# A change to a kernel

A Trainium2 kernel in Tile for eight cores. Each change is traced through the code before it is run; then its result is given, and at the end why.

## The inputs

From the reference program:

~~~python
kernel_name = 'mk_flamingo_gated_d1_seqx_r4_5b9086'
~~~

The reference program's inputs, by name, type and shape, before any split over the cores:

~~~text
x: bfloat16 [4, 512, 256]
ctx_1024: bfloat16 [4, 512, 256]
g_xattn: bfloat16 [1]
g_ffn: bfloat16 [1]
L0_xattn_Wq: bfloat16 [256, 256]
L0_xattn_bq: bfloat16 [256]
L0_xattn_Wk: bfloat16 [256, 256]
L0_xattn_bk: bfloat16 [256]
L0_xattn_Wv: bfloat16 [256, 256]
L0_xattn_bv: bfloat16 [256]
L0_xattn_Wo: bfloat16 [256, 256]
L0_xattn_bo: bfloat16 [256]
L0_ffn_q_node_w: bfloat16 [15, 256]
L0_ffn_q_node_b: bfloat16 [15]
L0_ffn_q_w1: bfloat16 [16, 256, 64]
L0_ffn_q_b1: bfloat16 [16, 64]
L0_ffn_q_w2: bfloat16 [16, 64, 256]
L0_ffn_q_b2: bfloat16 [16, 256]
L0_ffn_k_node_w: bfloat16 [15, 256]
L0_ffn_k_node_b: bfloat16 [15]
L0_ffn_k_w1: bfloat16 [16, 256, 64]
L0_ffn_k_b1: bfloat16 [16, 64]
L0_ffn_k_w2: bfloat16 [16, 64, 256]
L0_ffn_k_b2: bfloat16 [16, 256]
L0_ffn_v_node_w: bfloat16 [15, 256]
L0_ffn_v_node_b: bfloat16 [15]
L0_ffn_v_w1: bfloat16 [16, 256, 64]
L0_ffn_v_b1: bfloat16 [16, 64]
L0_ffn_v_w2: bfloat16 [16, 64, 256]
L0_ffn_v_b2: bfloat16 [16, 256]
~~~

## The kernel

This version passes the check below.

~~~python
from contextlib import ExitStack
import ml_dtypes
import numpy as np
import concourse.bass as bass
from concourse import mybir
from concourse.kernels.custom_comms.operand import DstId, get_peer_info, remote_transfer
from concourse.libnrt import PhysicalAddress, logical_to_physical_core_id
F32 = mybir.dt.float32
F16 = mybir.dt.float16
BF = mybir.dt.bfloat16
ACT = mybir.ActivationFunctionType
ALU = mybir.AluOpType
AX = mybir.AxisListType
BIG = 2.0**100
SHIFT = -16 * float(np.log(2.0))
NODE_POS = {"k": 0, "v": 32, "q": 64}
def input_shard_spec():
    b = ("core_a", "core_b")
    return {"x": (b, None, None), "ctx_1024": (b, None, None)}
def _tree_matrix():
    rows = np.zeros((16, 16), np.float32)
    for leaf in range(16):
        node = leaf + 15
        rights = 0
        while node > 0:
            parent = (node - 1) // 2
            right = node == 2 * parent + 2
            rows[parent, leaf] = 1.0 if right else -1.0
            rights += int(right)
            node = parent
        rows[15, leaf] = -rights
    return rows
def kernel(tc, ins, outs):
    nc = tc.nc
    out = outs[0]
    PE, V, S, G, SP = nc.tensor, nc.vector, nc.scalar, nc.gpsimd, nc.sync
    tree = _tree_matrix()
    bf = ml_dtypes.bfloat16
    def u16(m):
        return np.ascontiguousarray(m).view(np.uint16).reshape(128, -1)
    rm = np.zeros((128, 2), np.float32)
    for h in range(8):
        rm[16 * h : 16 * h + 16, h % 2] = 1.0
    c1 = np.concatenate([u16(np.eye(128).astype(bf)), u16(np.eye(128, dtype=np.float16)), u16(rm)], axis=1)
    c_1 = nc.inline_tensor(c1.view(bf), name="c_1")
    pl = np.zeros((128, 96), np.float16)
    nb = np.zeros((128, 2), bf)
    pm = np.zeros((96, 1024), bf)
    for n in NODE_POS.values():
        pl[n : n + 16, n : n + 16] = tree
        pl[n + 15, n + 16] = 1.0
        nb[n + 15] = 1.0
        pm[n : n + 16] = np.repeat(np.eye(16), 64, axis=1) * -BIG
    future = [np.arange(128)[:, None] > 2 * np.arange(64)[None, :] + p for p in range(2)]
    fm = (np.concatenate(future, axis=1) * -BIG).astype(bf)
    c2 = np.concatenate([u16(fm), u16(pl), u16(nb), u16(np.eye(128, dtype=np.float32))], axis=1)
    c_2 = nc.inline_tensor(c2.view(bf), name="c_2")
    c_pm = nc.inline_tensor(pm, name="c_pm")
    mk = np.zeros((2, 128, 256), np.float32)
    for p in range(2):
        mk[p] = np.where(np.arange(256)[None, :] <= 2 * np.arange(128)[:, None] + p, 0.0, -1e30)
    c_mask = nc.inline_tensor(mk, name="c_mask")
    with (
        tc.sbuf_pool(name="w", bufs=1) as W,
        tc.sbuf_pool(name="wk", bufs=2) as WK,
        tc.psum_pool(name="ps", bufs=3) as PS,
        tc.psum_pool(name="po", bufs=1) as PO,
    ):
        idle = W.tile([128, 512], BF, name="idle")
        warm = W.tile([128, 2], F32, name="warm")
        V.memset(warm[:], 0.0)
        V.memset(idle[:], 0.0)
        obank = PO.tile([128, 512], F32, name="obank")
        o_acc = obank[:, 0:272].rearrange("p (h d) -> p h d", h=16)
        V.memset(obank[:, 272:512], 0.0)
        par = V.snap(V.partition_id() % 2)
        kvpeer = W.tile([128, 2, 2, 256], F16, name="kvpeer")
        every = W.tile([128, 2, 8, 256], BF, name="every")
        def sb(shape, dt, name, src=None):
            t = W.tile(shape, dt, name=name)
            if src is not None:
                SP.dma_start(out=t[:], in_=src)
            return t
        wraw = {}
        def loadw(n, eng=SP):
            wraw[n] = W.tile([128, 2, 256], BF, name=n + "_raw")
            eng.dma_start(out=wraw[n][:], in_=ins["L0_xattn_" + n].rearrange("(t p) d -> p t d", p=128))
        S.activation(warm[:, 0:1], warm[:, 1:2], ACT.Exp)
        x2 = W.tile([128, 2, 512], BF, name="x2")
        S.dma_start(out=x2[:], in_=ins["x"][0].rearrange("(t q two) d -> q t (two d)", t=2, two=2))
        cs1 = sb([128, 260], BF, "cs1", c_1[:, :])
        idbf = cs1[:, 0:128]
        id16 = cs1[:, 128:256].bitcast(F16)
        rowm = cs1[:, 256:260].bitcast(F32)
        loadw("Wk")
        ctx_sb = W.tile([128, 4, 256], BF, name="ctx_sb")
        cv = ins["ctx_1024"][0].rearrange("(t p) d -> p t d", p=128)
        SP.dma_start(out=ctx_sb[:, 0:2], in_=cv[:, 0:2])
        loadw("Wq", S)
        bcb = W.tile([128, 4], BF, name="bcb")
        G.dma_start(out=bcb[:, 0:2], in_=ins["L0_xattn_bq"].rearrange("(t p) -> p t", p=128))
        G.dma_start(out=bcb[:, 2:4], in_=ins["L0_xattn_bk"].rearrange("(t p) -> p t", p=128))
        cs2 = sb([128, 482], BF, "cs2", c_2[:, :])
        pleaf = cs2[0:96, 128:224].bitcast(F16)
        nbc = cs2[0:96, 224:225]
        id32 = cs2[:, 226:482].bitcast(F32)
        loadw("Wv")
        SP.dma_start(out=ctx_sb[:, 2:4], in_=cv[:, 2:4])
        x_sb = W.tile([128, 2, 256], BF, name="x_sb")
        future = W.tile([128, 64], BF, name="future")
        nw_raw = W.tile([96, 256], BF, name="nw_raw")
        V.memset(nw_raw[:], 0.0)
        b2_s = W.tile([96, 3, 256], BF, name="b2_s")
        V.memset(b2_s[:], 0.0)
        V.memset(every[:, 0], 0.0)
        V.memset(every[:, 1, 0:4], 0.0)
        for r in range(4, 8, 2):
            S.copy(every[:, 1, r : r + 2], idle.rearrange("p (r d) -> p r d", r=2))
        w1, w2, w1raw = {}, {}, {}
        def load1(n):
            w1raw[n] = sb([128, 16, 128], BF, "w1r" + n, ins[f"L0_ffn_{n}_w1"].rearrange("l (p e) h -> p l (e h)", e=2))
            w1[n] = W.tile([128, 2, 16, 64], BF, name="w1" + n)
        def load2(n):
            w2[n] = sb([128, 8, 256], BF, "w2" + n, ins[f"L0_ffn_{n}_w2"].rearrange("(m l) h o -> (l h) m o", l=2))
        def loadb(i, n):
            o = NODE_POS[n]
            SP.dma_start(out=pm_s[o + 16 : o + 17, :], in_=ins[f"L0_ffn_{n}_b1"].rearrange("l h -> (l h)").unsqueeze(0))
            SP.dma_start(out=b2_s[o : o + 16, i, :], in_=ins[f"L0_ffn_{n}_b2"][:, :])
        bvb = sb([128, 256], BF, "bvb", ins["L0_xattn_bv"][:].unsqueeze(0).to_broadcast([128, 256]))
        gg = W.tile([128, 2], BF, name="gg")
        SP.dma_start(out=gg[:, 0:1], in_=ins["g_xattn"][:].unsqueeze(0).to_broadcast([128, 1]))
        loadw("Wo")
        bob = sb([128, 256], BF, "bob", ins["L0_xattn_bo"][:].unsqueeze(0).to_broadcast([128, 256]))
        load1("k")
        for n, o in NODE_POS.items():
            SP.dma_start(out=nw_raw[o : o + 15, :], in_=ins[f"L0_ffn_{n}_node_w"][:, :])
        load2("k")
        for n, o in NODE_POS.items():
            SP.dma_start(out=nbc[o : o + 15, :], in_=ins[f"L0_ffn_{n}_node_b"][:].unsqueeze(1))
        load1("v")
        pm_s = sb([96, 1024], BF, "pm_s", c_pm[:, :])
        loadb(0, "k")
        load2("v")
        loadb(1, "v")
        load1("q")
        load2("q")
        loadb(2, "q")
        SP.dma_start(out=gg[:, 1:2], in_=ins["g_ffn"][:].unsqueeze(0).to_broadcast([128, 1]))
        phalf = W.tile([128, 1], F32, name="phalf")
        G.memset(phalf[:], -0.5)
        shift = W.tile([128, 1], F32, name="shift")
        G.memset(shift[:], SHIFT)
        PT = [W.tile([128, 2 * t + 2, 16, 128], BF, name=f"PT{t}") for t in range(2)]
        for t in range(2):
            G.memset(PT[t][:, 2 * t + 1, :, 0:64], 0.0)
        V16 = W.tile([128, 4, 16, 17], F16, name="V16")
        nsel = W.tile([96, 2, 3, 128], F16, name="nsel")
        def ps(dt=F32, n=512):
            return PS.tile([128, n], dt, tag="m", name="m")
        def fill(n, w=128):
            for _ in range(n):
                PE.matmul(obank[:, 272 : 272 + w], lhsT=idle[:, 0:128], rhs=idle[:, 0:w], start=False, stop=True, skip_group_check=True)
        wT = {}
        def transw(n, copy):
            p = ps(BF, 1024)
            for dc in range(2):
                for oc in range(2):
                    PE.transpose(p[:, dc * 256 + oc * 128 : dc * 256 + (oc + 1) * 128], wraw[n][:, oc, dc * 128 : (dc + 1) * 128], idbf[:])
            wT[n] = W.tile([128, 2, 256], BF, name=n + "_T")
            copy(wT[n][:], p[:, 0:512].rearrange("p (a b) -> p a b", a=2))
        def layernorm(src, dst, t):
            st = WK.tile([128, 6], F32, name="st")
            ag = WK.tile([128, 2], F32, name="ag")
            rs = WK.tile([128, 1], F32, name="rs")
            V.bn_stats(st[:], src[:, t, :])
            V.bn_aggr(ag[:], st[:])
            V.tensor_scalar(rs[:], ag[:, 1:2], 1e-5, None, op0=ALU.add)
            G.tensor_tensor(rs[:], rs[:], phalf[:], op=ALU.pow)
            V.tensor_scalar(dst[:, t, :], src[:, t, :], ag[:, 0:1], rs[:, 0:1], op0=ALU.subtract, op1=ALU.mult)
        xn = W.tile([128, 2, 256], F16, name="xn")
        xst = W.tile([128, 2, 6], F32, name="xst")
        xag = W.tile([128, 2, 2], F32, name="xag")
        xrs = W.tile([128, 2], F32, name="xrs")
        bcol = W.tile([128, 4], F32, name="bcol")
        bqm = W.tile([128, 2, 2], F32, name="bqm")
        xnT = W.tile([128, 2, 256], F16, name="xnT")
        Q32 = W.tile([128, 2, 2, 256], F16, name="Q32")
        ctxT = W.tile([128, 2, 512], BF, name="ctxT")
        KT = W.tile([128, 2, 512], F16, name="KT")
        tg = W.tile([128, 2], F32, name="tg")
        xb = W.tile([128, 2, 256], F32, name="xb")
        tgbo = W.tile([128, 256], F32, name="tgbo")
        nbn = W.tile([96, 1], F32, name="nbn")
        def arrange(n, half):
            ls = slice(8 * half, 8 * half + 8)
            G.tensor_copy(w1[n][:, :, ls], w1raw[n][:, ls].rearrange("p l (e h) -> p e l h", e=2))
        def x_stats(t):
            V.bn_stats(xst[:, t], x2[:, t, bass.ds(par * 256, 256)])
            V.bn_aggr(xag[:, t], xst[:, t])
        def x_scale(t):
            V.tensor_scalar(xrs[:, t : t + 1], xag[:, t, 1:2], 1e-5, None, op0=ALU.add)
            G.tensor_tensor(xrs[:, t : t + 1], xrs[:, t : t + 1], phalf[:], op=ALU.pow)
        def x_norm(t):
            x_stats(t)
            x_scale(t)
        def x_apply(t):
            xt = x2[:, t, bass.ds(par * 256, 256)]
            V.tensor_scalar(xn[:, t, :], xt, xag[:, t, 0:1], xrs[:, t : t + 1], op0=ALU.subtract, op1=ALU.mult)
        def ctx_transpose(half):
            hs = slice(half * 256, half * 256 + 256)
            p = ps(BF, 1024)
            for dc in range(2):
                for t in range(2):
                    PE.transpose(p[:, dc * 256 + t * 128 : dc * 256 + (t + 1) * 128], ctx_sb[:, 2 * half + t, dc * 128 : (dc + 1) * 128], idbf[:])
            V.tensor_copy(ctxT[:, :, hs], p[:, 0:512].rearrange("p (a b) -> p a b", a=2))
        def keys(half, gs=(0, 1)):
            hs = slice(half * 256, half * 256 + 256)
            for g in gs:
                p = ps()
                for dc in range(2):
                    PE.matmul(p[:, 0:256], lhsT=wT["Wk"][:, dc, g * 128 : (g + 1) * 128], rhs=ctxT[:, dc, hs], start=dc == 0, stop=dc == 1)
                if half or g:
                    V.tensor_scalar(KT[:, g, hs], p[:, 0:256], bcol[:, 2 + g : 3 + g], None, op0=ALU.add)
                else:
                    S.activation(KT[:, g, hs], p[:, 0:256], ACT.Identity, bias=bcol[:, 2 + g : 3 + g])
        def qtrans(t):
            ts = slice(t * 128, (t + 1) * 128)
            p = ps(F16, 1024)
            for dc in range(2):
                PE.transpose(p[:, dc * 128 : (dc + 1) * 128], xn[:, t, dc * 128 : (dc + 1) * 128], id16[:])
            V.tensor_copy(xnT[:, :, ts], p[:, 0:256].rearrange("p (a b) -> p a b", a=2))
        def queries(t, g, on_act=False):
            ts = slice(t * 128, (t + 1) * 128)
            p = ps()
            for dc in range(2):
                PE.matmul(p[:, 0:128], lhsT=wT["Wq"][:, dc, g * 128 : (g + 1) * 128], rhs=xnT[:, dc, ts], start=dc == 0, stop=dc == 1)
            for hh in range(2):
                if on_act:
                    S.activation(Q32[:, g, hh, ts], p[:, 0:128], ACT.Identity, bias=bqm[:, hh, g : g + 1], scale=rowm[:, hh : hh + 1])
                else:
                    V.tensor_scalar(Q32[:, g, hh, ts], p[:, 0:128], bcol[:, g : g + 1], rowm[:, hh : hh + 1], op0=ALU.add, op1=ALU.mult)
        def vals(kbs):
            for kb in kbs:
                p = ps()
                for dc in range(2):
                    PE.matmul(p[:, 0:256], lhsT=ctxT[:, dc, kb * 128 : (kb + 1) * 128], rhs=wT["Wv"][:, dc, :], start=dc == 0, stop=dc == 1)
                V.tensor_tensor(V16[:, kb, :, 0:16], p[:, 0:256].rearrange("p (h d) -> p h d", h=16), bvb[:].rearrange("p (h d) -> p h d", h=16), op=ALU.add)
        idx = {"k": 0, "v": 1, "q": 2}
        O16 = W.tile([128, 2, 256], F16, name="O16")
        x1 = W.tile([128, 2, 256], F32, name="x1")
        z = W.tile([128, 2, 256], F32, name="z")
        zh = W.tile([128, 2, 2, 128], F16, name="zh")
        zl = W.tile([128, 2, 2, 128], F16, name="zl")
        sel = W.tile([96, 2, 128], F16, name="sel")
        nwT = W.tile([128, 2, 96], BF, name="nwT")
        def node_weights():
            p = ps(BF, 1024)
            nwv = nw_raw.rearrange("n (p e) -> n e p", e=2)
            for e in range(2):
                PE.transpose(p[:, e * 96 : (e + 1) * 96], nwv[:, e, :], idbf[0:96, 0:96])
            V.tensor_copy(nwT[:], p[:, 0:192].rearrange("p (a b) -> p a b", a=2))
        def heads(j):
            r, g, hh = j // 4, j // 2 % 2, j % 2
            return 8 * g + 2 * r + hh
        def score(t, kb, a, ST):
            q0 = 128 * t if kb < 2 * t + 1 else 128 * t + 64
            w = 128 * (t + 1) - q0
            diag = kb >= 2 * t
            s = ST.tile([128, 1024], F32, tag="st", name="st")
            for g in range(2):
                for i in range(2):
                    r = 2 * a + i
                    rs = slice(32 * r, 32 * r + 32)
                    c0 = i * 512 + g * 2 * w
                    PE.matmul(s[:, c0 : c0 + 2 * w], lhsT=KT[rs, g, kb * 128 : (kb + 1) * 128], rhs=Q32[rs, g, :, q0 : q0 + w], start=g == 0 or not diag, stop=not diag, skip_group_check=diag)
            halves = s.rearrange("p (i x) -> p i x", i=2)[:, :, 0 : 4 * w].rearrange("p i (h q) -> p i h q", h=4)
            for i in range(2 if diag else 0):
                PE.matmul(halves[:, i, :, 0:64], lhsT=idbf[:], rhs=future[:].unsqueeze(1).to_broadcast([128, 4, 64]), start=False, stop=True, skip_group_check=True)
            dst = PT[t][:, kb, 8 * a : 8 * a + 8, 128 - w : 128]
            S.activation(dst.rearrange("p (i h) q -> p i h q", i=2), halves, ACT.Exp, bias=shift[:, 0:1], scale=0.25)
        rcs = W.tile([128, 2, 16], F32, name="rcs")
        def normalize(t, o):
            V.reciprocal(rcs[:, t], o[:, :, 16])
            V.tensor_tensor(O16[:, t, :].rearrange("p (h d) -> p h d", h=16), o[:, :, 0:16], rcs[:, t].unsqueeze(2).to_broadcast([128, 16, 16]), op=ALU.mult)
        flag = W.tile([1, 1], mybir.dt.int32, name="flag")
        def guard():
            ge = WK.tile([128, 32], F32, name="ge")
            rv = rcs.rearrange("p t h -> p (t h)")
            V.tensor_scalar(ge[:], rv, 2.0**-110, None, op0=ALU.is_ge)
            V.scalar_tensor_tensor(ge[:], rv, 2.0**100, ge[:], op0=ALU.is_le, op1=ALU.mult)
            ok = WK.tile([128, 2], F32, name="ok")
            G.memset(ok[:, 1:2], 1.0)
            V.tensor_reduce(ok[:, 0:1], ge[:], axis=AX.X, op=ALU.min)
            yield
            p = ps()
            PE.matmul(p[0:1, 0:1], lhsT=ok[:, 0:1], rhs=ok[:, 1:2], start=True, stop=True)
            V.tensor_copy(flag[:], p[0:1, 0:1])
            yield
        def attend_with_max():
            masks = W.tile([128, 2, 256], F32, name="masks")
            S.dma_start(out=masks[:], in_=c_mask.rearrange("two q k -> q two k"))
            mask = W.tile([128, 256], F32, name="mask")
            V.tensor_copy(mask[:], masks[:, bass.ds(par, 1)].rearrange("q o k -> q (o k)"))
            quad = W.tile([128, 4], F32, name="quad")
            V.memset(quad[:], 0.0)
            for r in range(4):
                V.memset(quad[32 * r : 32 * r + 32, r : r + 1], 1.0)
            with tc.For_i(0, 16) as h:
                g, r, hh = h // 8, h % 8 // 2, h % 2
                qh = WK.tile([128, 256], F16, name="qh")
                qv = Q32.rearrange("p g h q -> p (g h) q")
                V.tensor_copy(qh[:], qv[:, bass.ds(g * 2 + hh, 1)].rearrange("p o q -> p (o q)"))
                m = WK.tile([128, 1], F32, name="mh")
                V.tensor_copy(m[:], quad[:, bass.ds(r, 1)])
                V.tensor_scalar(qh[:], qh[:], m[:, 0:1], None, op0=ALU.mult)
                kh = WK.tile([128, 512], F16, name="kh")
                V.tensor_copy(kh[:], KT[:, bass.ds(g, 1)].rearrange("p o k -> p (o k)"))
                vh = WK.tile([128, 4, 17], F16, name="vh")
                V.tensor_copy(vh[:], V16[:, :, bass.ds(h, 1)].rearrange("p k o d -> p k (o d)"))
                for t in range(2):
                    nk = 256 * (t + 1)
                    p = ps()
                    PE.matmul(p[:, 0:nk], lhsT=qh[:, t * 128 : (t + 1) * 128], rhs=kh[:, 0:nk], start=True, stop=True)
                    s = WK.tile([128, 512], F32, name="s")
                    if t:
                        V.tensor_copy(s[:, 0:256], p[:, 0:256])
                    V.tensor_tensor(s[:, nk - 256 : nk], p[:, nk - 256 : nk], mask[:], op=ALU.add)
                    mx = WK.tile([128, 1], F32, name="mx")
                    V.tensor_reduce(mx[:], s[:, 0:nk], axis=AX.X, op=ALU.max, negate=True)
                    nmx = WK.tile([128, 1], F32, name="nmx")
                    V.tensor_scalar(nmx[:], mx[:], 0.25, None, op0=ALU.mult)
                    P = WK.tile([128, 512], F16, name="P")
                    S.activation(P[:, 0:nk], s[:, 0:nk], ACT.Exp, bias=nmx[:, 0:1], scale=0.25)
                    pt = ps(F16, 1024)
                    for kb in range(nk // 128):
                        PE.transpose(pt[:, kb * 128 : (kb + 1) * 128], P[:, kb * 128 : (kb + 1) * 128], id16[:])
                    Pt = WK.tile([128, 512], F16, name="Pt")
                    S.copy(Pt[:, 0:nk], pt[:, 0:nk])
                    o = o_acc
                    for kb in range(nk // 128):
                        PE.matmul(o[:, 0, :], lhsT=Pt[:, kb * 128 : (kb + 1) * 128], rhs=vh[:, kb, :], start=kb == 0, stop=kb == nk // 128 - 1)
                    rc = WK.tile([128, 1], F32, name="rc")
                    V.reciprocal(rc[:], o[:, 0, 16:17])
                    V.tensor_scalar(O16[:, t, bass.ds(h * 16, 16)], o[:, 0, 0:16], rc[:, 0:1], None, op0=ALU.mult)
        def values(t, order):
            o = o_acc
            for n, kb in enumerate(order):
                for j in range(16):
                    PE.matmul(o[:, heads(j), :], lhsT=PT[t][:, kb, j, :], rhs=V16[:, kb, heads(j), :], start=n == 0 and j == 0, stop=n == len(order) - 1 and j == 15, skip_group_check=True)
                    if j % 8 == 7:
                        yield
            normalize(t, o)
            yield
        def project(t):
            yield 3
            OT = WK.tile([128, 2, 128], F16, name="OT")
            p = ps(F16, 1024)
            for dc in range(2):
                PE.transpose(p[:, dc * 128 : (dc + 1) * 128], O16[:, t, dc * 128 : (dc + 1) * 128], id16[:])
            V.tensor_copy(OT[:], p[:, 0:256].rearrange("p (a b) -> p a b", a=2))
            yield 2
            p = ps()
            for dc in range(2):
                PE.matmul(p[:, 0:256], lhsT=OT[:, dc, :], rhs=wT["Wo"][:, dc, :], start=dc == 0, stop=dc == 1)
            V.scalar_tensor_tensor(x1[:, t, :], p[:, 0:256], tg[:, 0:1], xb[:, t, :], op0=ALU.mult, op1=ALU.add)
            layernorm(x1, z, t)
            yield 9
            zv = z[:, t, :].rearrange("n (p e) -> n e p", e=2)
            p = ps()
            for e in range(2):
                PE.transpose(p[:, e * 128 : (e + 1) * 128], zv[:, e, :], id32[:])
            pz = p[:, 0:256].rearrange("p (a b) -> p a b", a=2)
            V.tensor_copy(zh[:, t], pz)
            V.tensor_tensor(zl[:, t], pz, zh[:, t], op=ALU.subtract)
            yield 3
            p = ps()
            for e in range(2):
                PE.matmul(p[0:96, 0:128], lhsT=nwT[:, e, :], rhs=zh[:, t, e, :], start=e == 0, stop=False)
            yield 2
            for e in range(2):
                PE.matmul(p[0:96, 0:128], lhsT=nwT[:, e, :], rhs=zl[:, t, e, :], start=False, stop=e == 1)
            bits = WK.tile([96, 128], F16, name="bits")
            V.tensor_scalar(bits[:], p[0:96, 0:128], nbn[:, 0:1], None, op0=ALU.is_ge)
            yield 2
            p = ps()
            PE.matmul(p[0:96, 0:128], lhsT=pleaf[:], rhs=bits[:], start=True, stop=True)
            for n, o in NODE_POS.items():
                V.tensor_scalar(nsel[o : o + 32, t, idx[n], :], p[o : o + 32, 0:128], 0.0, None, op0=ALU.not_equal)
            V.tensor_scalar(sel[:, t, :], p[0:96, 0:128], 0.0, None, op0=ALU.is_equal)
        KV2 = [W.tile([128, 2, 256], F16, name=f"KV2_{t}") for t in range(2)]
        Q2 = W.tile([128, 2, 2, 128], F16, name="Q2")
        evac = [0]
        def relu(dst, src):
            evac[0] += 1
            if evac[0] % 2:
                V.tensor_scalar(dst, src, 0.0, None, op0=ALU.max)
            else:
                S.activation(dst, src, ACT.Relu)
        hpool = []
        def hidden(n, t, hT):
            for half in range(2):
                p = hpool[0].tile([128, 512], F32, tag="h", name="h")
                for mm in range(4):
                    m = 4 * half + mm
                    sl = p[:, mm * 128 : (mm + 1) * 128]
                    for e in range(2):
                        PE.matmul(sl, lhsT=w1[n][:, e, 2 * m : 2 * m + 2, :].rearrange("p l h -> p (l h)"), rhs=zh[:, t, e, :], start=e == 0, stop=False)
                    PE.matmul(sl, lhsT=pm_s[:, m * 128 : (m + 1) * 128], rhs=nsel[:, t, idx[n], :], start=False, stop=True)
                    if mm == 3:
                        relu(hT[:, 4 * half : 4 * half + 4, :], p.rearrange("p (a b) -> p a b", a=4))
                    yield
        def leaves(n, t, hT):
            i = idx[n]
            p = ps()
            if n == "v":
                for m in range(8):
                    PE.matmul(p[:, 0:256], lhsT=hT[:, m, :], rhs=w2[n][:, m, :], start=m == 0, stop=False)
                    if m % 2:
                        yield
                PE.matmul(p[:, 0:256], lhsT=sel[:, t, :], rhs=b2_s[:, i, :], start=False, stop=True)
                V.tensor_copy(KV2[t][:, 1, :], p[:, 0:256])
            else:
                for oc in range(2):
                    sl = p[:, oc * 128 : (oc + 1) * 128]
                    for m in range(8):
                        PE.matmul(sl, lhsT=w2[n][:, m, oc * 128 : (oc + 1) * 128], rhs=hT[:, m, :], start=m == 0, stop=False)
                        if m % 4 == 3:
                            yield
                    PE.matmul(sl, lhsT=b2_s[:, i, oc * 128 : (oc + 1) * 128], rhs=sel[:, t, :], start=False, stop=True)
                if n == "k":
                    V.tensor_copy(KV2[t][:, 0, :], p[:, 0:256])
                else:
                    V.tensor_copy(Q2[:, t], p[:, 0:256].rearrange("p (a b) -> p a b", a=2))
        pend = [None]
        def second():
            if pend[0] is not None and next(pend[0], "end") == "end":
                pend[0] = None
        def pipeline(work, flush=True):
            for n, t, hT in work:
                g = hidden(n, t, hT)
                for c in range(8):
                    next(g)
                    if c == 7:
                        next(g, None)
                    yield
                    for _ in range(2 if c >= 4 else 0):
                        if pend[0] is not None:
                            second()
                            yield
                while pend[0] is not None:
                    second()
                    yield
                pend[0] = leaves(n, t, hT)
            while flush and pend[0] is not None:
                second()
                yield
        def new_hT():
            return WK.tile([128, 8, 128], F16, name="hT", bufs=6)
        def merge(main, side):
            for n in side:
                for _ in range(n):
                    next(main, None)
            for _ in main:
                pass
        fin = W.tile([128, 2, 256], BF, name="fin")
        hctx = ExitStack()
        with ExitStack() as comm:
            def send(to, mask_n, sem, src, dst_of):
                for arm in tc.SwitchCoreId([mybir.EngineType.Pool], n=128):
                    rank = arm.logical % 8
                    base = arm.logical - rank
                    peer = PhysicalAddress.from_phys(logical_to_physical_core_id(base + to(rank), arm.node_id_4, trn_type="TRN2"))
                    info = get_peer_info(arm.pa, peer)
                    eng = [e for e in range(16) if info.peer_dma_mask >> e & 1][:mask_n]
                    cc.remote_dma_fused(
                        [remote_transfer(dst_ids=[DstId(rid=peer.rid, pnc=peer.pnc)], dma_engine_mask=sum(1 << e for e in eng), remote_sem=cc.sems[sem].sem, src=src, dst=dst_of(rank))]
                    )
            with tc.manual_schedule(engines={mybir.EngineType.PE, mybir.EngineType.Activation, mybir.EngineType.DVE, mybir.EngineType.Pool}):
                fill(15, 240)
                transw("Wk", S.copy)
                x_norm(0)
                transw("Wq", S.copy)
                V.tensor_copy(bcol[:], bcb[:])
                for c in range(2):
                    V.tensor_scalar(bqm[:, c], bcol[:, 0:2], rowm[:, c : c + 1], None, op0=ALU.mult)
                x_stats(1)
                x_apply(0)
                x_scale(1)
                G.memset(V16[:, :, :, 16:17], 1.0)
                G.memset(nsel[:], 0.0)
                ctx_transpose(0)
                qtrans(0)
                V.tensor_copy(future[:], cs2[:, bass.ds(par * 64, 64)])
                transw("Wv", V.tensor_copy)
                x_apply(1)
                keys(0, (0,))
                queries(0, 0)
                queries(0, 1, True)
                keys(0, (1,))
                qtrans(1)
                S.activation(tg[:, 0:1], gg[:, 0:1], ACT.Tanh)
                fill(4)
                with tc.psum_pool(name="st", bufs=2) as ST:
                    v0, v1 = values(0, [0, 1]), values(1, [0, 1, 2, 3])
                    pj = project(0)
                    def go(g, n=1):
                        for _ in range(n):
                            next(g, None)
                    score(0, 0, 0, ST)
                    queries(1, 0)
                    queries(1, 1)
                    score(0, 0, 1, ST)
                    vals((0, 1))
                    fill(4)
                    score(0, 1, 0, ST)
                    V.tensor_copy(x_sb[:], x2[:, :, bass.ds(par * 256, 256)])
                    G.tensor_scalar(tgbo[:], bob[:], tg[:, 0:1], None, op0=ALU.mult)
                    for t in range(2):
                        G.tensor_tensor(xb[:, t, :], tgbo[:], x_sb[:, t, :], op=ALU.add)
                    arrange("k", 0)
                    arrange("k", 1)
                    ctx_transpose(1)
                    fill(2)
                    score(0, 1, 1, ST)
                    go(v0, 2)
                    score(1, 0, 0, ST)
                    keys(1)
                    transw("Wo", V.tensor_copy)
                    go(v0, 3)
                    score(1, 0, 1, ST)
                    fill(4)
                    node_weights()
                    vals((2,))
                    score(1, 1, 0, ST)
                    go(pj, 2)
                    fill(3)
                    go(pj)
                    G.tensor_scalar(nbn[:], nbc, -1.0, None, op0=ALU.mult)
                    cc = comm.enter_context(tc.collective(replica_groups=[list(range(8))], shared_outs=[kvpeer[:], every[:]], sems=4))
                    vals((3,))
                    score(1, 1, 1, ST)
                    go(v1, 2)
                    fill(6)
                    score(1, 2, 0, ST)
                    fill(6)
                    go(pj)
                    arrange("v", 0)
                    arrange("v", 1)
                    score(1, 2, 1, ST)
                    go(v1, 2)
                    go(pj)
                    fill(4)
                    score(1, 3, 0, ST)
                    go(pj)
                    fill(2)
                    go(v1, 2)
                    go(pj)
                    score(1, 3, 1, ST)
                    fill(6)
                    go(v1, 3)
                H = hctx.enter_context(tc.psum_pool(name="h", bufs=4))
                hpool.append(H)
                p1, gd = project(1), guard()
                def before():
                    yield next(p1)
                    step = next(p1)
                    next(gd)
                    yield step
                    next(p1)
                    S.activation(tg[:, 1:2], gg[:, 1:2], ACT.Tanh)
                    arrange("q", 0)
                    arrange("q", 1)
                    yield 4
                    next(gd)
                hk, hv = new_hT(), new_hT()
                merge(pipeline([("k", 0, hk), ("v", 0, hv)], flush=False), before())
            safe = nc.values_load(flag[0:1, 0:1], min_val=0, max_val=128)
            with tc.If(safe < 128):
                attend_with_max()
                for t in range(2):
                    again = project(t)
                    for _ in range(8 if t == 0 else 3):
                        next(again, None)
                for g in (hidden("k", 0, hk), leaves("k", 0, hk), hidden("v", 0, hv)):
                    for _ in g:
                        pass
            with tc.manual_schedule(engines={mybir.EngineType.PE, mybir.EngineType.Activation, mybir.EngineType.DVE, mybir.EngineType.Pool}):
                def after():
                    yield 1
                    for _ in range(3):
                        yield next(p1, 0)
                merge(pipeline([("q", 0, new_hT())], flush=False), after())
                for _ in p1:
                    pass
                for _ in pipeline([("k", 1, new_hT()), ("v", 1, new_hT())]):
                    pass
            hctx.close()
            send(lambda r: r ^ 1, 16, 0, KV2[0][:], lambda r: kvpeer[:, 0])
            send(lambda r: r ^ 1, 16, 1, KV2[1][:], lambda r: kvpeer[:, 1])
            cc.wait_inc(cc.sems[0], 16, acquire=[kvpeer[:, 0]])
            cc.wait_inc(cc.sems[1], 16, acquire=[kvpeer[:, 1]])
            kv = [KV2[0][:], KV2[1][:], kvpeer[:, 0], kvpeer[:, 1]]
            def softmax2(t):
                p = ps()
                for j in range(4):
                    for oc in range(2):
                        PE.matmul(p[:, j * 128 : (j + 1) * 128], lhsT=Q2[:, t, oc, :], rhs=kv[j][:, 0, oc * 128 : (oc + 1) * 128], start=oc == 0, stop=oc == 1)
                mx = WK.tile([128, 1], F32, name="mx2")
                V.tensor_reduce(mx[:], p[:], axis=AX.X, op=ALU.max, negate=True)
                nmx = WK.tile([128, 1], F32, name="nmx2")
                V.tensor_scalar(nmx[:], mx[:], 0.0625, None, op0=ALU.mult)
                P2 = WK.tile([128, 512], F16, name="P2")
                den = WK.tile([128, 1], F32, name="den2")
                S.activation(P2[:], p[:], ACT.Exp, bias=nmx[:, 0:1], scale=0.0625, accum_out=den[:, 0:1])
                yield
                pt = ps(F16, 1024)
                for j in range(4):
                    PE.transpose(pt[:, j * 128 : (j + 1) * 128], P2[:, j * 128 : (j + 1) * 128], id16[:])
                PT2 = WK.tile([128, 512], F16, name="PT2")
                for hh in range(2):
                    hs = slice(hh * 256, (hh + 1) * 256)
                    (V.tensor_copy if hh else S.copy)(PT2[:, hs], pt[:, hs])
                rs = WK.tile([128, 1], F32, name="rs2")
                V.reciprocal(rs[:], den[:])
                rt = WK.tile([128, 1], F32, name="rt2")
                V.tensor_tensor(rt[:], rs[:], tg[:, 1:2], op=ALU.mult)
                yield
                po = ps()
                for j in range(4):
                    PE.matmul(po[:, 0:256], lhsT=PT2[:, j * 128 : (j + 1) * 128], rhs=kv[j][:, 1, :], start=j == 0, stop=j == 3)
                V.scalar_tensor_tensor(fin[:, t, :], po[:, 0:256], rt[:, 0:1], x1[:, t, :], op0=ALU.mult, op1=ALU.add)
                yield
            with tc.manual_schedule(engines={mybir.EngineType.PE}), tc.psum_pool(name="h2", bufs=2) as H:
                hpool[0] = H
                s0, s1 = softmax2(0), softmax2(1)
                next(s0)
                for _ in pipeline([("q", 1, new_hT())]):
                    pass
                next(s1)
                next(s0)
                next(s0)
                next(s1)
                next(s1)
            ov = out.rearrange("b (t q two) d -> t q b (two d)", t=2, two=2)
            for t in range(2):
                send(lambda r: 0, 8, 2 + t, fin[:, t, :], lambda r: every[:, t, r, :])
            ov = out.rearrange("b (t q two) d -> t q b (two d)", t=2, two=2)
            for t in range(2):
                for arm in tc.SwitchCoreId([mybir.EngineType.Pool], n=128):
                    if arm.logical % 8 == 0:
                        cc.wait_inc(cc.sems[2 + t], 64, acquire=[every[:, t]])
                SP.dma_start(out=ov[t], in_=every[:, t].rearrange("q (b two) d -> q b (two d)", two=2))
~~~

## The check

Each version is built for the chip and then run in the instruction-level simulator with its race detector on. The run must end, and the outputs must be finite and agree with the reference within bounds. A version can fail by a data race, a semaphore race, a deadlock, NaN or inf, wrong values, a read of memory that it has not written, or a refusal by the build. The simulator fills memory that was never written with NaN and refuses most reads of bytes that still belong to an earlier tile. Tile gives a tile its slot at its first write; tiles of one tag take their slots in the order in which the code first writes them, while other ready work may be reordered; a deadlock over slots is found when the kernel is built. The race detector takes semaphore waits and drains, with what follows from them, as order. Queue order serves between TensorE's matmuls and transposes, except in the row-tile case below; on another engine it does not order a compute instruction's write after an earlier compute instruction's read, whatever the distance. It also counts as data races, when nothing orders them, two engines on one PSUM bank and 32-partition quadrant, reads included; two matmuls from different row tiles of one tiling mode into one bank and quadrant; and two Pool instructions in which different Q7 cores both read or both write the same 16 partitions, the cores being counted from each operand's start partition. A wait on an engine's compute instruction covers its earlier compute instructions. Most reads of SBUF or PSUM bytes last written under another tensor's name are refused, padding included.

## Change 1, to the kernel above

~~~diff
--- before.py
+++ after.py
@@ -176,7 +176,7 @@
             V.bn_aggr(ag[:], st[:])
             V.tensor_scalar(rs[:], ag[:, 1:2], 1e-5, None, op0=ALU.add)
             G.tensor_tensor(rs[:], rs[:], phalf[:], op=ALU.pow)
-            V.tensor_scalar(dst[:, t, :], src[:, t, :], ag[:, 0:1], rs[:, 0:1], op0=ALU.subtract, op1=ALU.mult)
+            return lambda: V.tensor_scalar(dst[:, t, :], src[:, t, :], ag[:, 0:1], rs[:, 0:1], op0=ALU.subtract, op1=ALU.mult)
         xn = W.tile([128, 2, 256], F16, name="xn")
         xst = W.tile([128, 2, 6], F32, name="xst")
         xag = W.tile([128, 2, 2], F32, name="xag")
@@ -363,8 +363,9 @@
             for dc in range(2):
                 PE.matmul(p[:, 0:256], lhsT=OT[:, dc, :], rhs=wT["Wo"][:, dc, :], start=dc == 0, stop=dc == 1)
             V.scalar_tensor_tensor(x1[:, t, :], p[:, 0:256], tg[:, 0:1], xb[:, t, :], op0=ALU.mult, op1=ALU.add)
-            layernorm(x1, z, t)
+            apply = layernorm(x1, z, t)
             yield 9
+            apply()
             zv = z[:, t, :].rearrange("n (p e) -> n e p", e=2)
             p = ps()
             for e in range(2):
@@ -509,54 +510,52 @@
                     score(0, 0, 0, ST)
                     queries(1, 0)
                     queries(1, 1)
+                    V.tensor_copy(x_sb[:], x2[:, :, bass.ds(par * 256, 256)])
                     score(0, 0, 1, ST)
+                    fill(2)
+                    score(0, 1, 0, ST)
                     vals((0, 1))
-                    fill(4)
-                    score(0, 1, 0, ST)
-                    V.tensor_copy(x_sb[:], x2[:, :, bass.ds(par * 256, 256)])
                     G.tensor_scalar(tgbo[:], bob[:], tg[:, 0:1], None, op0=ALU.mult)
                     for t in range(2):
                         G.tensor_tensor(xb[:, t, :], tgbo[:], x_sb[:, t, :], op=ALU.add)
                     arrange("k", 0)
                     arrange("k", 1)
                     ctx_transpose(1)
-                    fill(2)
                     score(0, 1, 1, ST)
                     go(v0, 2)
+                    keys(1)
                     score(1, 0, 0, ST)
-                    keys(1)
-                    transw("Wo", V.tensor_copy)
+                    fill(4)
                     go(v0, 3)
                     score(1, 0, 1, ST)
-                    fill(4)
+                    transw("Wo", V.tensor_copy)
+                    go(pj, 2)
+                    score(1, 1, 0, ST)
+                    go(pj)
+                    vals((2, 3))
                     node_weights()
-                    vals((2,))
-                    score(1, 1, 0, ST)
-                    go(pj, 2)
-                    fill(3)
-                    go(pj)
                     G.tensor_scalar(nbn[:], nbc, -1.0, None, op0=ALU.mult)
                     cc = comm.enter_context(tc.collective(replica_groups=[list(range(8))], shared_outs=[kvpeer[:], every[:]], sems=4))
-                    vals((3,))
                     score(1, 1, 1, ST)
+                    fill(4)
                     go(v1, 2)
-                    fill(6)
                     score(1, 2, 0, ST)
-                    fill(6)
+                    fill(4)
                     go(pj)
                     arrange("v", 0)
                     arrange("v", 1)
                     score(1, 2, 1, ST)
                     go(v1, 2)
+                    fill(3)
                     go(pj)
-                    fill(4)
                     score(1, 3, 0, ST)
-                    go(pj)
-                    fill(2)
+                    fill(3)
                     go(v1, 2)
                     go(pj)
                     score(1, 3, 1, ST)
-                    fill(6)
+                    fill(3)
+                    go(pj)
+                    fill(3)
                     go(v1, 3)
                 H = hctx.enter_context(tc.psum_pool(name="h", bufs=4))
                 hpool.append(H)
~~~

### Trace

1. Hunks in order.
 - `layernorm`: the last `V.tensor_scalar` into `dst` becomes a returned lambda. It touches `z`, `x1`, and WK tags `ag` and `rs` (bufs=2).
 - `project`: `apply = layernorm(x1, z, t)` stands before `yield 9`, and `apply()` after it.
 - First attention block: the `x_sb` copy, `vals((0, 1))`, `keys(1)`, `transw("Wo")`, `node_weights()`, `vals`, the `fill` calls and the `go(pj)` calls move. These touch PS tag "m" (3 slots), ST tag "st" (2 slots), `obank`, `V16`, `KT` and `nwT`.
 - No shape, pool, semaphore or DMA changes.

2. The lambda. It captures `dst`, `src`, `t`, `ag` and `rs` of its own call, so each call binds its own tiles. `layernorm` is called only in `project`. The operands and dtypes are those of the old line, on SBUF and VectorE. The read of `z` is `zv = z[:, t, :]...`, just below `apply()`, so `z` is written before the transposes, under the same name.

3. How many times is `pj` advanced? `project` has six yields, so seven calls finish it: 1 nothing, 2 `OT`, 3 `x1` and statistics, 4 apply and `zh`, 5 `zh` matmuls, 6 `zl` matmuls and `bits`, 7 `nsel` and `sel`. In the new order, `go(pj, 2)` gives 1 and 2, the call after `score(1, 1, 0)` gives 3, after `score(1, 2, 0)` 4, after `score(1, 2, 1)` 5, after `score(1, 3, 0)` 6, and after `score(1, 3, 1)` 7. That makes seven, so `sel` and `nsel` for t=0 exist before `hidden("k", 0, hk)`.

4. Are the inputs of each `pj` call written earlier?
 - Call 2 reads `O16[:, 0]`. `values(0, [0, 1])` has four yields plus the one after `normalize`. `go(v0, 2)` does kb=0, and `go(v0, 3)` does kb=1 and `normalize`, ahead of `go(pj, 2)`.
 - Call 3 reads `wT["Wo"]`, made by `transw("Wo", ...)` on the line before `go(pj, 2)`, and `xb`, written by the G loop earlier.
 - Call 5 reads `nwT`, made by `node_weights()` before `score(1, 1, 1)`.
 - Call 6 reads `nbn`, written after `node_weights()`.
 All are in place.

5. Values and scores. `vals((0, 1))` now follows `score(0, 1, 0)`, yet precedes `go(v0, 2)`, which first reads `V16[:, 0]`. The scores for kb 0 and 1 of t=0 are all issued before `go(v0, 2)`. For v1, the first pair (kb=0) needs `score(1, 0, *)`. The second (kb=1) follows `score(1, 1, 1)`. The third (kb=2) follows `score(1, 2, 1)` and `vals((2, 3))`. The last three follow `score(1, 3, 1)`. `keys(1)` follows `ctx_transpose(1)` and writes `KT` columns 256:512, read from `score(1, 2, 0)` on. The `x_sb` copy reads `x2` and precedes its reader, the `xb` loop.

6. Does the `fill` reshuffle disturb `obank`? `fill` writes columns from 272 with `start=False` and zero operands. `values` opens with `start=True` on j=0 only, which clears the bank's bits but not its data. Later fills overwrite or add zero in their own columns, while o_acc columns are untouched. v1's opening matmul comes after `normalize(0, ...)` in the code, and Tile serializes two engines on one bank of one tensor. The sums stay intact.

7. PSUM slots. Banks: PS 3, `obank` 1, ST 2 tiles of 4 KiB = 4, total 8, as before. Could a held "m" tile starve PE? The only tile held over a yield here is that of calls 5 to 6. Between them stand `score(1, 3, 0)`, `fill(3)` and `go(v1, 2)`, none of which calls `ps()`. Every other "m" tile is read out by code beside its matmuls, so engine orders follow one program order and no cycle forms.

8. The deferred `apply` for t=1. `before()` makes p1 calls 1, 2 and 3, and call 4 comes in `after()`, past `with tc.If(safe < 128)`. So `ag` and `rs` of p1 stay live across the If. Inside the If, `again` runs eight calls for t=0 and three for t=1, each with a `layernorm`. Instances by tag: #1 pj, #2 p1 (held), #3 again(0), #4 again(1), against two slots.

9. Is that a slot deadlock at build? #1 is released at pj call 4, long before. #3 can take its slot. again(0) goes through call 4, where `apply()` is the last reader of #3, so the slot is freed inside the same If body. #4 can take that freed slot while #2 keeps the other. Slots come from a free pool, so #4 need not have #2's slot. A strict alternation of slots would instead wait on p1's later apply, and that would be a cycle. The free-pool rule closes this, though it is the tightest spot.

10. What does the If body compute now? `again` for t=1 stops after call 3, which rewrites `x1[:, 1]` and fresh statistics but never calls its `apply`. p1's `apply` then normalizes the new `x1` with the statistics of #2, taken from the unguarded attention. Step 8's liveness is therefore also a logic fault: `z[:, 1]` can be wrong when the fallback runs.

11. Does the fallback run? `guard` requires `rcs` between 2^-110 and 2^100 for all 32 values per row. With `exp(0.25*s + SHIFT)`, SHIFT being -16 ln 2, a failure needs scores hundreds in size or a row sum below 2^-100. Queries come from a normalized `x`. The input-drawing code is not printed, but draws of ordinary scale leave the flag at 128 and skip the body. With the body skipped, #2's `ag` and `rs` hold their own bytes and x1[:, 1] is the one they were measured on, so `apply` is right.

12. Order on the normal path. `rs` is finished by G's pow before V's deferred read, a tracked dependence between engines. `x1` has no later writer on this path. `z[:, 1]` is read by the transposes directly after, and `fin` reads `x1` only later. `cc` is entered after `nbn` as before, with its four semaphores and waits unchanged.

13. Weighing. The one real fault, stale statistics in the fallback, lies on a branch that ordinary inputs do not take, and the slot question closes by free-pool allocation. The riskiest new access is p1's `apply` reading `ag` and `rs` across the If. It is closed by again(0)'s own `apply()`, which frees the other slot for #4. The forecast is a pass, with remaining doubt on slot allocation and on the drawn inputs.

Verdict before the run: it passes the check (chance of passing: 80 in 100).

### Result

The version deadlocked.

~~~text
concourse.bass_interp.DeadlockException: Deadlock detected!
Tile ag_838 (needed by I-751, BassTileConditionalBlock from kernel.py::577) is waiting for a slot of tag 'ag' (without tag= or offset=, a tile's tag is its name) of pool 'wk' (bufs=2); only 1 of that tag's slots is held (by ag_666), but this control-flow block can't start until as many are free as its body uses.
If the tiles on a line above must be live at the same time, raise bufs= for their tag or give some of them another tag.
Core 0, ins I-959, InstMatmult from kernel.py::408 deadlocked waiting for instruction I-848, InstTensorCopy from kernel.py::374 to complete in instruction I-959
Core 0, ins I-959, InstMatmult from kernel.py::408 deadlocked waiting for instruction I-942, InstMatmult from kernel.py::408 to start in instruction I-959
Core 0, ins I-960, InstMatmult from kernel.py::408 deadlocked waiting for instruction I-848, InstTensorCopy from kernel.py::374 to complete in instruction I-960
Core 0, ins I-960, InstMatmult from kernel.py::408 deadlocked waiting for instruction I-942, InstMatmult from kernel.py::408 to start in instruction I-960
Core 0, ins I-961, InstMatmult from kernel.py::409 deadlocked waiting for instruction I-861, InstTensorScalarPtr from kernel.py::389 to complete in instruction I-961
Core 0, ins I-961, InstMatmult from kernel.py::409 deadlocked waiting for instruction I-942, InstMatmult from kernel.py::408 to start in instruction I-961
Core 0, ins I-961, InstMatmult from kernel.py::409 deadlocked waiting for instruction I-960, InstMatmult from kernel.py::408 to start in instruction I-961
Core 0, ins I-962, InstTensorScalarPtr from kernel.py::179 deadlocked waiting for instruction I-871, InstTensorScalarPtr from kernel.py::365 to complete in instruction I-962
Core 0, ins I-964, InstMatmult from kernel.py::372 deadlocked waiting for instruction I-962, InstTensorScalarPtr 
~~~

## Trying a fix

The message says that I-751, the If block of line 577, cannot start until as many `ag` slots are free as its body uses. The body calls `again` past `layernorm` for t=0 and t=1: two tiles, ag_838 among them, against bufs=2. ag_666, likely p1's, holds one slot, because its last reader is the lambda I-962 of line 179, run in `after()` behind the If. I-962 in turn waits for I-871 of line 365. The lines on I-959 to I-961 follow; the I-964 line is cut. The changed `return lambda` sets it off, and step 9's free-pool rule does not apply; `rs` has the same slip. A repair must need no slot and also cure step 10's stale statistics. More bufs would cure only the slots; W tiles indexed by t do both.

~~~diff
--- before.py
+++ after.py
@@ -169,13 +169,13 @@
             wT[n] = W.tile([128, 2, 256], BF, name=n + "_T")
             copy(wT[n][:], p[:, 0:512].rearrange("p (a b) -> p a b", a=2))
+        ag = W.tile([128, 2, 2], F32, name="ag")
+        rs = W.tile([128, 2], F32, name="rs")
         def layernorm(src, dst, t):
             st = WK.tile([128, 6], F32, name="st")
-            ag = WK.tile([128, 2], F32, name="ag")
-            rs = WK.tile([128, 1], F32, name="rs")
             V.bn_stats(st[:], src[:, t, :])
-            V.bn_aggr(ag[:], st[:])
-            V.tensor_scalar(rs[:], ag[:, 1:2], 1e-5, None, op0=ALU.add)
-            G.tensor_tensor(rs[:], rs[:], phalf[:], op=ALU.pow)
-            return lambda: V.tensor_scalar(dst[:, t, :], src[:, t, :], ag[:, 0:1], rs[:, 0:1], op0=ALU.subtract, op1=ALU.mult)
+            V.bn_aggr(ag[:, t], st[:])
+            V.tensor_scalar(rs[:, t : t + 1], ag[:, t, 1:2], 1e-5, None, op0=ALU.add)
+            G.tensor_tensor(rs[:, t : t + 1], rs[:, t : t + 1], phalf[:], op=ALU.pow)
+            return lambda: V.tensor_scalar(dst[:, t, :], src[:, t, :], ag[:, t, 0:1], rs[:, t : t + 1], op0=ALU.subtract, op1=ALU.mult)
         xn = W.tile([128, 2, 256], F16, name="xn")
         xst = W.tile([128, 2, 6], F32, name="xst")
~~~

`ag` and `rs` leave WK, so the If asks for no slot of either, and `st` is dead before the block. If the body runs, again(1) rewrites the same columns that p1's `apply` reads, so the statistics match the new `x1`. The two W tiles hold 24 bytes per partition and replace two WK tags of two slots. The slices are those of `xag` and `xrs`. What remains is a fault that the build stop hid in the reordered attention block. Chance of passing: 88 in 100.

The patched version passed the check.

The pass confirms that the slot wait is gone; it does not show that the fallback's statistics are right, since nothing printed shows that the If body ran, and the patched version was not run on a chip. The patch cures the fault and keeps the deferred `apply()` for both t. By the code, again(1) now rewrites the columns that p1's `apply()` reads. No other printed place needs the same mending. The try's "must need no slot" is too strict for the deadlock alone: the message itself offers a larger `bufs` or another tag, and it is the stale statistics that ask for more.

## Why change 1 failed

The rule that decides comes from the message: a control-flow block "can't start until as many are free as its body uses". Slots freed inside the body do not count towards its start. In the passing kernel `layernorm` read `ag` and `rs` to the end before `yield 9`, so p1 held neither across the If. The build stops while the instructions are being ordered.

On a chip. The build stops while the instructions are being ordered, so no program exists and nothing reaches a chip.

The trace in hindsight. Step 9 went wrong, after step 8 had put the right place on paper. It let the body start with one free slot and reuse it: "The free-pool rule closes this". That treats the If's body as ordinary code whose tiles take slots one by one. An If that is scheduled as one discrete unit was the reason to count the body's needs together at its start.

Step 13 repeats the error when it says that again(0)'s `apply()` frees the slot for the next tile. The stale statistics that it names are a fault by the code, but not the only one: slots for the If's body are counted at build, whatever the inputs.

Step 10's second fault follows from the code; no run is shown to have taken that branch. The call counts in steps 3 and 8 hold.

To carry over. When a change defers a tile's last read past a Tile `If`, count the slots of that tag held on entry by tiles that the body does not use, plus all those the block's body uses (at most `bufs`, however many tiles it writes: the passing kernel's body writes more "m" tiles than that tag has slots), and compare the sum with `bufs`; a slot freed midway through the body does not help the block to start.
